# A change to a kernel

A Trainium2 kernel in raw Bass. Each change is traced through the code before it is run; then its result is given, and at the end why.

## The inputs

From the reference program:

~~~python
kernel_name = 'mk_gnn_resnorm_d1_gnn_r32_3bf533'
~~~

The reference program's inputs, by name, type and shape:

~~~text
x: float32 [3125, 128]
src: int32 [100000]
dst: int32 [100000]
edge_type_8: int32 [100000]
node_type_8: int32 [3125]
L0_gnn_Wk: float32 [2, 8, 128, 128]
L0_gnn_Wq: float32 [2, 8, 128, 128]
L0_gnn_Wv: float32 [2, 8, 128, 128]
L0_gnn_Wa: float32 [2, 8, 128, 128]
L0_gnn_pri: float32 [2, 8, 8]
L0_gnn_Watt: float32 [2, 8, 8, 16, 16]
L0_gnn_Wmsg: float32 [2, 8, 8, 16, 16]
L0_gnn_skip: float32 [2, 8]
L0_gnn_ln_g: float32 [2, 128]
L0_gnn_ln_b: float32 [2, 128]
L0_gnn_Wff: float32 [128, 128]
L0_gnn_bff: float32 [128]
~~~

## The kernel

This version passes the check below. Parts that the changes do not touch are left out, as marked.

~~~python
from contextlib import ExitStack, contextmanager
import numpy as np
import concourse.bass as bass
from concourse import mybir
F32 = mybir.dt.float32
BF16 = mybir.dt.bfloat16
I32 = mybir.dt.int32
ALU = mybir.AluOpType
ACT = mybir.ActivationFunctionType
AX = mybir.AxisListType
ds = bass.ds
P = 128
NODES, HID = 3125, 128
EDGES = 100000
HEADS, HS = 8, 16
TYPES, RELS, LAYERS = 8, 8, 2
EPS = 1e-5
NP = 125
NT = NODES // NP
BT = 5
NBATCH = NT // BT
BN = BT * NP
KEY_CUT = 3 * NP
EP = 125
EC = EDGES // EP
EB = 4
# ... lines 27 to 34 left out
HALF = TILES // 2
# ... lines 36 to 38 left out
LO = 64
HI = -(-NODES // LO)
CHUNK = 50
CHUNK_PAIRS = EC // CHUNK // 2
LINE = 2 * HID
# ... lines 44 to 47 left out
class Steps:
    def __init__(self, engine, sem):
        self.engine, self.sem, self.count, self.steps = engine, sem, 0, 0
# ... lines 51 to 56 left out
    def chained(self, instruction):
        self.step(instruction)
        self.wait()
    @contextmanager
    def loop(self, trips, steps_each):
        start, steps = self.count, self.steps
        with self.engine.Fori(0, trips) as i:
            self.count = start + i * steps_each
            yield i
        assert self.steps - steps == steps_each, self.steps - steps
        self.count = start + trips * steps_each
START, DMA_START = 1, 16
# ... lines 69 to 71 left out
    def take(self, shape, dt=F32, rows=P):
        count = int(np.prod(shape))
        words = -(-count * (2 if dt == BF16 else 4) // 64) * 16
        ap = self.whole[0:rows, self.used:self.used + words]
        self.used += words
        if dt != F32:
            ap = ap.bitcast(dt)
        ap = ap[:, 0:count]
        if len(shape) > 1:
            names = "abcd"[:len(shape)]
            ap = ap.rearrange(f"p ({' '.join(names)}) -> p {' '.join(names)}", **dict(zip(names, shape)))
        return ap
def build(nc, x, src, dst, etype, ntype, Wk, Wq, Wv, Wa, pri, Watt, Wmsg, skip, ln_g, ln_b, Wff, bff, out):
    ctx = ExitStack()
    with ctx:
        def sb(name, shape, dt=F32):
            return ctx.enter_context(nc.sbuf_tensor(name, shape, dt))
        def sem(name):
            return ctx.enter_context(nc.semaphore(name))
# ... lines 91 to 101 left out
        ident = sb("ident", [P, P])
        zeros = sb("zeros", [P, P])
        primer = sb("primer", [1, BT + 4, 16])
        before = sb("before", [HI, HI])
# ... lines 106 to 112 left out
        emb = sb("emb", [NP, NT, HID])
# ... lines 114 to 118 left out
        skip_sig = sb("skip_sig", [P, TYPES])
# ... lines 120 to 124 left out
        wff = sb("wff", [P, HID])
        bff_row = sb("bff_row", [P, HID])
# ... lines 127 to 134 left out
        current = sb("current", [NP, BT, HID])
        emb_t = sb("emb_t", [P, BN])
# ... lines 137 to 139 left out
        area = sb("area", [P, 12288])
        lines_arena = Arena(lines[:, :, :, :].rearrange("p a b c -> p (a b c)"))
        scratch_arena = Arena(scratch[:, :])
        area_arena = Arena(area[:, :])
# ... lines 144 to 152 left out
        area_arena.used = 0
# ... lines 154 to 173 left out
        table_rows = [area_arena.take([RELS, LINE], F32, NP) for _ in range(BT)]
        query_out = area_arena.take([BT, HID], F32, NP)
        area_arena.used = 0
        last_rows = area_arena.take([BT, OUT_LINE], F32, NP)
        den_inv = area_arena.take([BT, HEADS], F32, NP)
        agg = area_arena.take([BT, HID], F32, NP)
        gate = area_arena.take([BT, HID], F32, NP)
        mixed = area_arena.take([BT, HID], F32, NP)
        squares = area_arena.take([BT, HID], F32, NP)
# ... lines 183 to 188 stand in the diff
        row_info = [area_arena.take([2, GR]) for _ in range(2)]
        spread = area_arena.take([ROW_TILES, P])
        score = [area_arena.take([ROW_TILES, EB, HEADS]) for _ in range(2)]
        row_max = [area_arena.take([ROW_TILES, HEADS]) for _ in range(2)]
        row_den = [area_arena.take([ROW_TILES, HEADS]) for _ in range(2)]
        prob = [area_arena.take([ROW_TILES, EB, HEADS]) for _ in range(2)]
        max_wide = area_arena.take([ROW_TILES, HEADS, HS])
        den_wide = area_arena.take([ROW_TILES, HEADS, HS])
        run_max = [area_arena.take([GR + 1]) for _ in range(2)]
        factor = area_arena.take([2, GR])
        scaled = area_arena.take([2, GR])
        run_sum = [area_arena.take([2, GR]) for _ in range(2)]
        out_rows = [sb(f"out_rows{u}", [P, ROW_TILES, OUT_LINE]) for u in range(2)]
        ps = ctx.enter_context(nc.psum_tensor("ps", [P, 8, 512], F32))
# ... lines 203 to 215 left out
        s_hist = [sem(f"histogram_chunk{u}") for u in range(2)]
# ... lines 217 to 232 left out
        s_blk_used = [sem(f"blocks_used{u}") for u in range(2)]
        s_rel = sem("relation_matrices_ready")
        s_et = sem("embedding_transposed")
        s_etc = sem("embedding_copied")
        s_mask = sem("masked_ready")
# ... lines 238 to 240 left out
        s_q = sem("queries_ready")
        s_qc = sem("queries_copied")
        s_q_out = sem("queries_out")
        s_tk = sem("key_lines_ready")
        s_tv = sem("value_lines_ready")
        s_tkc = sem("key_lines_copied")
        s_tvc = sem("value_lines_copied")
# ... lines 248 to 254 left out
        s_rq = sem("row_queries_ready")
        s_prod = sem("products_ready")
# ... lines 257 to 266 left out
        s_half_used = [sem(f"values_summed{k}") for k in range(2)]
        s_mt = sem("maximum_transposed")
        s_ut = sem("row_totals_transposed")
        s_run = sem("running_maximum_ready")
        s_grow = sem("growth_started")
        s_fac_in = sem("factor_exponents_ready")
        s_fac = sem("factors_ready")
        s_scaled = sem("totals_scaled")
        s_sums = sem("running_sums_ready")
        s_back = sem("rows_transposed_back")
        s_row = sem("rows_copied")
        s_row_out = [sem(f"rows_out{u}") for u in range(2)]
        s_li = sem("last_indices_ready")
        s_lr_in = sem("last_rows_in")
        s_ag = sem("aggregates_ready")
        s_at = sem("aggregates_transposed")
# ... lines 283 to 288 stand in the diff
        s_cur = sem("batch_copied")
        s_emb = sem("embedding_ready")
        s_skip = sem("skip_exponentials_ready")
        s_gain = sem("gain_applied")
        s_ht = sem("head_transposed")
        s_htc = sem("head_copied")
        s_hy = sem("head_ready")
        s_xa = sem("input_again")
        s_var2 = sem("final_variance_ready")
        s_sd2 = sem("final_deviation_ready")
        s_res = sem("result_ready")
        s_out = sem("result_out")
        N_CONST = 10
        BLK_LOADS = 4
        NODE_LOADS = 3 + 3 * HEADS
        block = ctx.enter_context(nc.Block())
        def part_uses(u):
# ... lines 306 to 312 stand in the diff
            for t, a in ((dst_i, dst), (src_i, src), (ety_i, etype)):
                sp.dma_start(t, a.rearrange("(p c) -> p c", p=EP)).then_inc(s_edges_in, 16)
            sp.dma_start(emb[:, :, :], x.rearrange("(t p) d -> p t d", p=NP)).then_inc(s_emb_in, 16)
            type_int = masked[:, :, :].rearrange("p a b -> p (a b)")[:, 0:NODES].bitcast(I32)
            for t, a in ((type_int, ntype.partition_broadcast(P)),
                         (type_col[:, :], ntype.rearrange("(t p) -> p t", p=NP)),
                         (wff[:, :], Wff), (bff_row[:, :], bff.partition_broadcast(P))):
                with nc.allow_non_contiguous_dma("types of the nodes"):
# ... lines 321 to 330 left out
            def output_weights(l):
                if l > 0:
                    sp.wait_ge(s_emb, START + NBATCH * l)
# ... lines 334 to 336 left out
                sp.dma_start(skip_sig[:, :], skip[l].partition_broadcast(P)).then_inc(s_late_in, 16)
# ... lines 338 to 343 left out
            sp.dma_start(markers.rearrange("(p k r) c -> p k (r c)", p=P, k=4),
                         zeros[:, 0:RC // 2].bitcast(I32).unsqueeze(1).broadcast_to([P, 4, RC // 2])).then_inc(s_zero_out, 16)
# ... lines 346 to 362 left out
            def node_stores(l):
                with sp.Fori(0, NBATCH) as b:
                    for j in range(BT):
                        sp.wait_ge(s_tkc, START + (l * NBATCH + b) * BT + (j + 1))
                        sp.wait_ge(s_tvc, START + (l * NBATCH + b) * BT + (j + 1))
                        sp.dma_start(line_table.rearrange("(t p r) c -> t p (r c)", p=NP, r=RELS)[ds(b * BT + j, 1)].rearrange("o p c -> p (o c)"),
                                     table_rows[j].rearrange("p r c -> p (r c)")).then_inc(s_t_out[j], 16)
                    sp.wait_ge(s_qc, START + l * NBATCH + b + 1)
                    sp.dma_start(query_table[0:NODES, :].rearrange("(t p) d -> p t d", p=NP)[:, ds(b * BT, BT), :],
                                 query_out).then_inc(s_q_out, 16)
            def edge_loads(l, g, half, u, first):
                if not first:
                    sp.wait_ge(s_prod, START + l * GROUPS + g - 1)
                sp.dma_start(slot_idx[u][:, :], codes[:, ds(g * SLOTS, SLOTS)]).then_inc(s_idx_in[u], 16)
                if not first:
                    sp.wait_ge(s_rq, START + l * GROUPS + g - 1)
                    sp.wait_ge(s_fac_in, START + l * GROUPS + g - 1)
                for t in range(ROW_TILES):
                    node = sp.value_load(first_nodes[0:1, ds(g * ROW_TILES + t, 1)], min_val=0, max_val=NODES - 1)
                    sp.dma_start(window[u][:, t, :], query_table[ds(node, P), :]).then_inc(s_win_in[u], 16)
                sp.dma_start(row_info[u], row_node.rearrange("k (g r) -> g k r", r=GR)[ds(g, 1)].rearrange("o k r -> (o k) r").partition_broadcast(P)).then_inc(s_ri_in[u], 16)
            for l in range(LAYERS):
                node_stores(l)
                sp.wait_ge(s_q_out, DMA_START + 16 * NBATCH * (l + 1))
                sp.wait_ge(s_pad_out, 16)
                for j in range(BT):
                    sp.wait_ge(s_t_out[j], DMA_START + 16 * NBATCH * (l + 1))
                if l == 0:
                    sp.wait_ge(s_rows_in, 16 * BLK_LOADS)
                    for u in range(2):
                        sp.wait_ge(s_blk_used[u], START + NBATCH)
# ... lines 394 to 401 left out
            with sp.Fori(0, NBATCH) as b:
                sp.wait_ge(s_res, START + b)
                sp.wait_ge(s_lr_in, 16 * BT * (NBATCH * (LAYERS - 1) + b + 1))
                sp.dma_start(x_again, x.rearrange("(t p) d -> p t d", p=NP)[:, ds(b * BT, BT), :]).then_inc(s_xa, 16)
# ... lines 406 to 409 left out
        def _(pool):
            own = Steps(pool, s_pool)
# ... lines 412 to 438 left out
            with pool.Fori(0, NBATCH) as b:
                for u in range(2):
                    pool.wait_ge(s_blk_used[u], START + b)
                    pool.tensor_copy(block_idx[u], block_of[:, ds((2 * b + u) * PART, PART)]).then_inc(s_blk_idx[u], 1)
# ... lines 443 to 448 left out
            def gathers(l, g, half, u, first):
                pool.wait_ge(s_idx_in[u], 16 * (l * part_uses(u) + half + 1))
                for k in range(SLOTS):
                    if k in (0, SLOTS // 2):
                        if not first:
                            pool.wait_ge(s_half_used[k * 2 // SLOTS], START + l * GROUPS + g - 1)
# ... lines 455 to 458 left out
            for l in range(LAYERS):
                for j in range(BT):
                    pool.wait_ge(s_t_out[j], DMA_START + 16 * NBATCH * (l + 1))
# ... lines 462 to 465 left out
                for u in range(2):
                    pool.wait_ge(s_row_out[u], DMA_START + 16 * (l + 1) * part_uses(u))
                with pool.Fori(0, NBATCH) as b:
                    pool.wait_ge(s_ag, START + l * NBATCH + b)
                    pool.tensor_copy(last_idx[:, :], info[:, ds(b * BT, BT), 3]).then_inc(s_li, 1)
                    pool.wait_ge(s_li, l * NBATCH + b + 1)
# ... lines 472 to 477 left out
        def _(pe):
            def bank(k, rows, a, b):
                return ps[0:rows, k, a:b]
            def wide(k, rows, a, b):
                return bank(k + a // 512, rows, a % 512, (b - 1) % 512 + 1)
# ... lines 483 to 486 left out
            with pe.Fori(0, CHUNK_PAIRS) as i:
                for u in range(2):
                    pe.wait_ge(s_hot[u], i + 1)
                    for c in range(CHUNK):
                        mm = pe.matmul(bank(0, HI, 0, LO), onehot_hi[u][:, c, :], onehot_lo[u][:, c, :],
                                       start=False, stop=False, skip_group_check=True)
                    mm.then_inc(s_hist[u], 1)
# ... lines 494 to 498 left out
            pe.transpose(bank(2, 2, 0, P), last_col, ident[:, :]).then_inc(s_pe_idx, 1)
            pe.wait_ge(s_idx_vec, 4)
            pe.transpose(bank(3, P, 0, 2), prior_row, ident[0:2, 0:2]).then_inc(s_pe_idx, 1)
            pe.wait_ge(s_rows_in, 16 * BLK_LOADS)
            for k in range(2):
                for h in range(2):
                    mm = pe.transpose(bank(4 + k, P, h * HALF, (h + 1) * HALF), tile_rows[:, k, h, :], ident[0:HALF, 0:HALF])
            pe.matmul(bank(6, P, 0, TILES), ones_row[:, :], base_row, start=True, stop=True).then_inc(s_pe_idx, 1)
            def transposed(source, ready):
                for j in range(BT):
                    mm = pe.transpose(wide(0, P, j * P, j * P + NP), source[:, j, :], ident[0:NP, 0:NP])
                mm.then_inc(ready, 1)
            def node_stage(l):
                pe.wait_ge(s_rel, l + 2)
# ... lines 513 to 523 stand in the diff
                    for k in range(2):
                        for part, (lo, hi) in enumerate(((0, KEY_CUT), (KEY_CUT, BN))):
                            for t in range(TYPES):
                                mm = pe.matmul(bank(2 + 2 * k + part, P, 0, hi - lo), weights[:, t, k, :], masked[:, t, lo:hi],
                                               start=(t == 0), stop=(t == TYPES - 1))
                        mm.then_inc(s_kt, 1)
                    pe.wait_ge(s_qc, START + n)
                    for j in range(BT):
                        for t in range(TYPES):
# ... lines 533 to 538 stand in the diff
                            pe.wait_ge(copied, START + n * BT + j)
                            for half in range(2):
# ... lines 541 to 546 stand in the diff
                pe.wait_ge(s_prod, START + l * GROUPS + g)
                for t in range(ROW_TILES):
                    mm = pe.matmul(bank(0, P, t * P, (t + 1) * P), spread[:, t, :], window[u][:, t, :], start=True, stop=True)
                mm.then_inc(s_rq, 1)
            def transposes(l, g, u, first):
                G = l * GROUPS + g
                pe.wait_ge(s_maxw, G + 1)
                if not first:
                    pe.wait_ge(s_fac_in, START + G)
                for t in range(ROW_TILES):
                    mm = pe.transpose(bank(5, P, t * P, (t + 1) * P), max_wide[:, t, :, :].rearrange("p h c -> p (h c)"), ident[:, :])
                mm.then_inc(s_mt, 1)
                if not first:
                    pe.wait_ge(s_scaled, START + G - 1)
                for half in range(2):
                    pe.wait_ge(s_pv, 2 * G + half + 1)
                    for t in range(half * ROW_TILES // 2, (half + 1) * ROW_TILES // 2):
                        for k in range(EB):
                            mm = pe.matmul(bank(1 + 2 * u, P, t * P, (t + 1) * P), lines[:, u, t * EB + k, HID:LINE], ident[:, :],
                                           start=(k == 0), stop=(k == EB - 1))
                    mm.then_inc(s_half_used[half], 1)
                pe.wait_ge(s_denw, G + 1)
                for t in range(ROW_TILES):
                    mm = pe.transpose(bank(2 + 2 * u, P, t * P, (t + 1) * P), den_wide[:, t, :, :].rearrange("p h c -> p (h c)"), ident[:, :])
                mm.then_inc(s_ut, 1)
            def back(l, g, u, first):
                G = l * GROUPS + g
                pe.wait_ge(s_sums, START + 2 * G + 2)
                if not first:
                    pe.wait_ge(s_row, START + G)
                for t in range(ROW_TILES):
                    pe.transpose(bank(6, P, t * P, (t + 1) * P), run_sum[u][:, 0, t * P:(t + 1) * P], ident[:, :])
                for t in range(ROW_TILES):
                    mm = pe.matmul(bank(7, P, t * HEADS, (t + 1) * HEADS), run_sum[u][:, 1, t * P:(t + 1) * P], head_pick[:, :], start=True, stop=True)
                mm.then_inc(s_back, 1)
            def edge_stage(l):
                pe.wait_ge(s_tkc, START + NT * (l + 1))
                pe.wait_ge(s_tvc, START + NT * (l + 1))
                pe.wait_ge(s_qc, START + NBATCH * (l + 1))
# ... lines 586 to 588 left out
                with pe.Fori(0, PAIRS - 1) as i:
# ... lines 590 to 594 left out
                transposes(l, GROUPS - 2, 1, False)
                back(l, GROUPS - 3, 0, False)
                transposes(l, GROUPS - 1, 0, False)
                back(l, GROUPS - 2, 1, False)
                back(l, GROUPS - 1, 0, False)
            def output_stage(l):
# ... lines 601 to 626 stand in the diff
                output_stage(l)
        @block.scalar
        def _(act):
            copy = ACT.Copy
            def copied_wide(dst_ap, k, rows, width, done):
                src_ap = ps[0:rows, k:k + 2, :].rearrange("p a c -> p (a c)")[:, 0:BT * P].rearrange("p (t c) -> p t c", t=BT)
                act.activation(dst_ap, src_ap[:, :, 0:width], copy).then_inc(done, 1)
            def node_stage(l):
# ... lines 635 to 647 stand in the diff
                        act.wait_ge(s_kt, 2 * n + k + 1)
                        act.activation(kv_t[:, k, 0:KEY_CUT], ps[:, 2 + 2 * k, 0:KEY_CUT], copy)
                        act.activation(kv_t[:, k, KEY_CUT:BN], ps[:, 3 + 2 * k, 0:BN - KEY_CUT], copy).then_inc(s_ktc, 1)
# ... lines 651 to 661 stand in the diff
                act.activation(prob[u], score[u], ACT.Exp).then_inc(s_prob, 1)
                act.wait_ge(s_max, G + 1)
                if not first:
                    act.wait_ge(s_mt, START + G)
                act.activation(max_wide, row_max[u].unsqueeze(3).broadcast_to([P, ROW_TILES, HEADS, HS]), copy).then_inc(s_maxw, 1)
            def factors(l, g):
                G = l * GROUPS + g
                act.wait_ge(s_fac_in, START + G + 1)
                act.activation(factor, factor, ACT.Exp).then_inc(s_fac, 1)
            def sums_widened(l, g, u, first):
                G = l * GROUPS + g
                act.wait_ge(s_den, G + 1)
                if not first:
                    act.wait_ge(s_ut, START + G)
                act.activation(den_wide, row_den[u].unsqueeze(3).broadcast_to([P, ROW_TILES, HEADS, HS]), copy).then_inc(s_denw, 1)
            def rows_stored(l, g, half, u):
                G = l * GROUPS + g
                act.wait_ge(s_back, START + G + 1)
                act.wait_ge(s_row_out[u], DMA_START + 16 * (l * part_uses(u) + half))
                act.activation(out_rows[u][:, :, 0:HID], ps[:, 6, :].rearrange("p (t d) -> p t d", t=ROW_TILES), copy)
                act.activation(out_rows[u][:, :, HID:OUT_LINE],
                               ps[:, 7, 0:ROW_TILES * HEADS].rearrange("p (t d) -> p t d", t=ROW_TILES), copy).then_inc(s_row, 1)
                act.wait_ge(s_row, START + G + 1)
                act.dma_start(row_table.rearrange("(g t p) c -> g p t c", t=ROW_TILES, p=P)[ds(g, 1)].rearrange("o p t c -> (o p) t c"),
                              out_rows[u][:, :, :]).then_inc(s_row_out[u], 16)
            def edge_stage(l):
# ... lines 688 to 693 left out
                with act.Fori(0, PAIRS - 1) as i:
# ... lines 695 to 699 left out
                factors(l, GROUPS - 2)
                exponentials(l, GROUPS - 1, 0, False)
                sums_widened(l, GROUPS - 1, 0, False)
                rows_stored(l, GROUPS - 2, PAIRS - 1, 1)
                factors(l, GROUPS - 1)
                rows_stored(l, GROUPS - 1, PAIRS, 0)
# ... lines 706 to 726 stand in the diff
                output_stage(l)
        @block.vector
        def _(dve):
            own = Steps(dve, s_dve)
            chained = own.chained
# ... lines 732 to 741 left out
            dve.scalar_tensor_tensor(out=blk[:, :, 0:EB], in0=blocks4(src_i), scalar=float(RELS), in1=blocks4(ety_i),
                                     op0=ALU.mult, op1=ALU.add).then_inc(s_blocks_ready, 1)
# ... lines 744 to 750 left out
            with dve.Fori(0, CHUNK_PAIRS) as i:
                for u in range(2):
                    dve.wait_ge(s_hist[u], START + i)
                    for digits, iota, hot, n in ((dst_hi, iota_hi, onehot_hi[u], HI), (dst_lo, iota_lo, onehot_lo[u], LO)):
                        ins = dve.tensor_tensor(hot, digits[:, ds((2 * i + u) * CHUNK, CHUNK)].unsqueeze(2).broadcast_to([EP, CHUNK, n]),
                                                iota[0:EP, :].unsqueeze(1).broadcast_to([EP, CHUNK, n]), ALU.is_equal)
                    ins.then_inc(s_hot[u], 1)
# ... lines 758 to 784 left out
            for k in range(2):
                own.step(dve.tensor_tensor_scan(held[:, k, :], mark[:, k, :], mark[:, k, :], 0.0, ALU.max, ALU.max))
            own.wait()
# ... lines 788 to 790 left out
            chained(dve.tensor_copy(last_row[:, 1:P + 1], ps[0:2, 2, 0:P]))
            dve.tensor_tensor_scan(prior_row, last_row[:, 0:P], last_row[:, 0:P], 0.0, ALU.max, ALU.max).then_inc(s_idx_vec, 1)
            dve.wait_ge(s_pe_idx, 5)
            chained(dve.tensor_copy(prior_col, ps[:, 3, 0:2]))
            for k in range(2):
                own.step(dve.tensor_scalar(held[:, k, :], held[:, k, :], prior_col[:, k:k + 1], None, ALU.max))
            own.wait()
            dve.tensor_scalar(row_out[:, 0, :], held[:, 0, :], -1.0, None, ALU.add).then_inc(s_rows_ready, 1)
            dve.tensor_scalar(row_out[:, 1, :], mark[:, 0, :], 0.0, RESET, ALU.is_gt, ALU.mult).then_inc(s_rows_ready, 1)
            chained(dve.tensor_tensor(row_out[:, 2, :], row_iota[:, :], held[:, 1, :], ALU.subtract))
            dve.tensor_scalar(row_out[:, 2, :], row_out[:, 2, :], float(BLOCKS - 1), None, ALU.min).then_inc(s_rows_ready, 1)
            dve.tensor_copy(node_int, row_out[:, 0, :]).then_inc(s_rows_ready, 1)
            dve.wait_ge(s_pe_idx, 6)
            dve.tensor_copy(block_of[:, :], ps[:, 5, 0:TILES]).then_inc(s_block_of, 1)
# ... lines 805 to 815 stand in the diff
                dve.wait_ge(s_blk_in[u], 16 * PART * (b + 1))
                dve.wait_ge(s_blk_used[u], START + b)
                dve.tensor_copy(codes[:, slots].rearrange("p (t k) -> p t k", k=EB), block_in[u][:, :, 0:EB])
                chained(dve.tensor_tensor(slot_ok[u], block_in[u][:, :, EB:2 * EB], node_of[:, tiles].unsqueeze(2).broadcast_to([P, PART, EB]), ALU.is_equal))
                dve.tensor_scalar(limit[:, slots], slot_ok[u].rearrange("p t k -> p (t k)"), 2 * OFF, -OFF, ALU.mult, ALU.add).then_inc(s_blk_used[u], 1)
            def node_stage(l):
                dve.wait_ge(s_weights_in, 16 * NODE_LOADS * (l + 1))
# ... lines 823 to 840 stand in the diff
                dve.wait_ge(s_rq, START + G)
                for t in range(ROW_TILES):
                    ins = dve.tensor_scalar(spread[:, t, :], row_info[u][:, 0, t * P:(t + 1) * P],
                                            tile_base[:, ds(g * ROW_TILES + t, 1)], None, ALU.is_equal)
                ins.then_inc(s_spread, 1)
            def scores(l, g, half, u):
# ... lines 847 to 849 left out
                dve.wait_ge(s_rq, START + G + 1)
                dve.tensor_tensor(keys.rearrange("p (t k) d -> p t k d", k=EB), keys.rearrange("p (t k) d -> p t k d", k=EB),
                                  ps[:, 0, :].rearrange("p (t d) -> p t d", d=HID).unsqueeze(2).broadcast_to([P, ROW_TILES, EB, HID]),
                                  ALU.mult).then_inc(s_prod, 1)
                dve.wait_ge(s_prod, START + G + 1)
                flat = score[u].rearrange("p t k h -> p (t k) h")
                dve.tensor_reduce(flat, keys.rearrange("p s (h c) -> p s h c", c=HS), AX.X, ALU.add).then_inc(s_sum, 1)
                dve.wait_ge(s_sum, G + 1)
                dve.tensor_tensor(flat, flat, limit[:, ds(g * SLOTS, SLOTS)].unsqueeze(2).broadcast_to([P, SLOTS, HEADS]),
# ... lines 859 to 866 left out
            def running_max(l, g, u, first):
                G = l * GROUPS + g
                peak = run_max[u]
                dve.wait_ge(s_mt, START + G + 1)
                if first:
                    dve.memset(peak[:, 0:1], 0.0).then_inc(s_run, 1)
                    dve.tensor_tensor_scan(peak[:, 1:GR + 1], row_info[u][:, 1, :], ps[:, 5, :], 0.0, ALU.add, ALU.max).then_inc(s_run, 1)
                else:
                    dve.wait_ge(s_run, 2 * G)
                    dve.tensor_copy(peak[:, 0:1], run_max[1 - u][:, GR:GR + 1]).then_inc(s_run, 1)
                    dve.tensor_tensor_scan(peak[:, 1:GR + 1], row_info[u][:, 1, :], ps[:, 5, :], run_max[1 - u][:, GR:GR + 1],
                                           ALU.add, ALU.max).then_inc(s_run, 1)
                dve.wait_ge(s_run, 2 * G + 2)
                dve.wait_ge(s_sums, START + 2 * G)
                dve.tensor_tensor(factor[:, 0, :], peak[:, 0:GR], row_info[u][:, 1, :], ALU.add).then_inc(s_grow, 1)
                dve.tensor_tensor(factor[:, 1, :], ps[:, 5, :], peak[:, 1:GR + 1], ALU.subtract)
                dve.wait_ge(s_grow, G + 1)
                dve.tensor_tensor(factor[:, 0, :], factor[:, 0, :], peak[:, 1:GR + 1], ALU.subtract).then_inc(s_fac_in, 1)
            def weighted(l, g, u):
                G = l * GROUPS + g
                dve.wait_ge(s_prob, G + 1)
                dve.tensor_reduce(row_den[u], prob[u].rearrange("p t k h -> p t h k"), AX.X, ALU.add).then_inc(s_den, 1)
                for half in range(2):
                    part = slice(half * SLOTS // 2, (half + 1) * SLOTS // 2)
                    values = lines[:, u, part, HID:LINE].rearrange("p s (h c) -> p s h c", c=HS)
                    dve.tensor_tensor(values, values, prob[u].rearrange("p t k h -> p (t k) h")[:, part, :].unsqueeze(3)
                                      .broadcast_to([P, SLOTS // 2, HEADS, HS]), ALU.mult).then_inc(s_pv, 1)
            def running_sums(l, g, u, first):
                G = l * GROUPS + g
                dve.wait_ge(s_fac, G + 1)
                dve.wait_ge(s_ut, START + G + 1)
                dve.tensor_tensor(scaled, ps[:, 1 + 2 * u:3 + 2 * u, :], factor[:, 1:2, :].broadcast_to([P, 2, GR]), ALU.mult).then_inc(s_scaled, 1)
                dve.wait_ge(s_scaled, START + G + 1)
                if not first:
                    dve.wait_ge(s_back, START + G - 1)
                    dve.wait_ge(s_sums, START + 2 * G)
                for k in range(2):
                    dve.tensor_tensor_scan(run_sum[u][:, k, :], factor[:, 0, :], scaled[:, k, :],
                                           0.0 if first else run_sum[1 - u][:, k, GR - 1:GR], ALU.mult, ALU.add).then_inc(s_sums, 1)
            def edge_stage(l):
                def turn(g, half, u):
                    spreads(l, g, half, u)
                    weighted(l, g - 1, 1 - u)
                    running_sums(l, g - 2, u, False)
                    running_max(l, g - 1, 1 - u, False)
                    scores(l, g, half, u)
# ... lines 913 to 923 left out
                with dve.Fori(0, PAIRS - 1) as i:
                    turn(3 + 2 * i, i + 1, 1)
                    turn(4 + 2 * i, i + 2, 0)
# ... lines 927 to 930 left out
            def mean_free(t, inv):
                def per_tile(k):
                    return stats[:, k, :].unsqueeze(2).broadcast_to([NP, BT, HID])
                chained(dve.tensor_reduce(stats[:, 0, :], t, AX.X, ALU.add))
                chained(dve.tensor_scalar(stats[:, 0, :], stats[:, 0, :], 1.0 / HID, None, ALU.mult))
                chained(dve.tensor_tensor(t, t, per_tile(0), ALU.subtract))
                chained(dve.tensor_tensor(squares, t, t, ALU.mult))
                chained(dve.tensor_reduce(stats[:, 1, :], squares, AX.X, ALU.add))
                dve.tensor_scalar(stats[:, 2, :], stats[:, 1, :], 1.0 / HID, EPS, ALU.mult, ALU.add).then_inc(inv, 1)
# ... lines 940 to 968 stand in the diff
                    mean_free(mixed, s_var)
                    dve.wait_ge(s_sd, n + 1)
                    chained(dve.reciprocal(stats[:, 3, :], stats[:, 3, :]))
# ... lines 972 to 989 stand in the diff
                output_stage(l)
_INS = ["x", "src", "dst", "edge_type_8", "node_type_8", "L0_gnn_Wk", "L0_gnn_Wq", "L0_gnn_Wv", "L0_gnn_Wa", "L0_gnn_pri",
        "L0_gnn_Watt", "L0_gnn_Wmsg", "L0_gnn_skip", "L0_gnn_ln_g", "L0_gnn_ln_b", "L0_gnn_Wff", "L0_gnn_bff"]
def kernel(**inputs):
    import concourse.bacc as _bacc
# ... lines 995 to 1004 left out
~~~

## The check

Each version is built for the chip and then run in the instruction-level simulator with its race detector on. The run must end, and the outputs must be finite and agree with the reference within bounds. A version can fail by a data race, a semaphore race, a deadlock, NaN or inf, wrong values, a read of memory that it has not written, or a refusal by the build. The simulator fills memory that was never written with NaN and refuses most reads of bytes that still belong to an earlier tile.

## Change 1, to the kernel above

~~~diff
--- before.py
+++ after.py
@@ -183,6 +183,7 @@
         stats = area_arena.take([4, BT], F32, NP)
         x_again = area_arena.take([BT, HID], F32, NP)
         result = area_arena.take([BT, HID], F32, NP)
+        head_t = area_arena.take([BN])
         area_arena.used = 0
         slot_idx = [sb(f"slot_idx{u}", [P, SLOTS], I32) for u in range(2)]
         window = [area_arena.take([ROW_TILES, HID]) for _ in range(2)]
@@ -283,6 +284,8 @@
         s_atc = sem("aggregates_copied")
         s_am = sem("masked_aggregates_ready")
         s_y = sem("outputs_ready")
+        s_yu = sem("outputs_used")
+        s_hu = sem("head_used")
         s_ye = sem("output_exponentials_ready")
         s_var = sem("variance_ready")
         s_sd = sem("deviation_ready")
@@ -306,7 +309,7 @@
             return PAIRS + 1 if u == 0 else PAIRS
         @block.sync
         def _(sp):
-            for s in (*s_half_used, *s_hist, *s_blk_used, s_etc, s_tkc, s_tvc, s_qc, s_mask, s_tk, s_tv, s_et, s_q, s_rq, s_fac_in, s_ut, s_scaled, s_back, s_row, s_res, s_ag, s_emb, s_sums, s_prod, s_mt):
+            for s in (*s_half_used, *s_hist, *s_blk_used, s_etc, s_tkc, s_tvc, s_qc, s_mask, s_tk, s_tv, s_et, s_q, s_rq, s_fac_in, s_ut, s_scaled, s_back, s_row, s_res, s_ag, s_emb, s_sums, s_prod, s_mt, s_at, s_atc, s_am, s_yu, s_hu, s_htc, s_hy):
                 sp.sem_inc(s, START)
             for k, s in enumerate((*s_t_out, s_q_out, *s_row_out, s_out)):
                 sp.dma_start(primer[:, k, :], x[0:1, 0:16]).then_inc(s, DMA_START)
@@ -513,11 +516,13 @@
                 pe.wait_ge(s_weights_in, 16 * NODE_LOADS * (l + 1))
                 if l == 0:
                     pe.wait_ge(s_block_of, 3)
-                with pe.Fori(0, NBATCH) as b:
+                def batch_transposed(b):
                     n = l * NBATCH + b
                     pe.wait_ge(s_etc, START + n)
                     pe.wait_ge(s_cur, n + 1)
                     transposed(current, s_et)
+                def turn(b, more):
+                    n = l * NBATCH + b
                     pe.wait_ge(s_mask, START + n + 1)
                     pe.wait_ge(s_tkc, START + n * BT)
                     pe.wait_ge(s_tvc, START + n * BT)
@@ -533,6 +538,8 @@
                             mm = pe.matmul(wide(6, NP, j * HID, (j + 1) * HID), masked[:, t, j * NP:(j + 1) * NP], weights[:, t, 2, :],
                                            start=(t == 0), stop=(t == TYPES - 1))
                     mm.then_inc(s_q, 1)
+                    if more:
+                        batch_transposed(b + 1)
                     pe.wait_ge(s_ktc, 2 * n + 2)
                     for j in range(BT):
                         for k, (ready, copied) in enumerate(((s_tk, s_tkc), (s_tv, s_tvc))):
@@ -541,6 +548,10 @@
                                 mm = pe.matmul(bank(2 + 2 * k + half, NP, 0, 512), kv_t[:, k, j * NP:(j + 1) * NP],
                                                rel_mats[:, k, half * 4:half * 4 + 4, :].rearrange("p r d -> p (r d)"), start=True, stop=True)
                             mm.then_inc(ready, 1)
+                batch_transposed(0)
+                with pe.Fori(0, NBATCH - 1) as b:
+                    turn(b, True)
+                turn(NBATCH - 1, False)
             def row_queries(l, g, half, u):
                 pe.wait_ge(s_win_in[u], 16 * ROW_TILES * (l * part_uses(u) + half + 1))
                 pe.wait_ge(s_spread, l * GROUPS + g + 1)
@@ -601,26 +612,52 @@
                 last = l == LAYERS - 1
                 pe.wait_ge(s_row, START + GROUPS * (l + 1))
                 pe.wait_ge(s_late_in, 16 * 4 * (l + 1))
-                with pe.Fori(0, NBATCH) as b:
+                def aggregates(b):
                     n = l * NBATCH + b
                     pe.wait_ge(s_ag, START + n + 1)
-                    pe.wait_ge(s_emb, START + n)
-                    if last:
-                        pe.wait_ge(s_res, START + b)
+                    pe.wait_ge(s_atc, START + n)
                     transposed(agg, s_at)
-                    pe.wait_ge(s_am, n + 1)
+                def outputs(b):
+                    n = l * NBATCH + b
+                    pe.wait_ge(s_am, START + n + 1)
+                    pe.wait_ge(s_yu, START + n)
                     for j in range(BT):
                         for t in range(TYPES):
                             mm = pe.matmul(wide(2, NP, j * HID, (j + 1) * HID), masked[:, t, j * NP:(j + 1) * NP], weights[:, t, 3, :],
                                            start=(t == 0), stop=(t == TYPES - 1))
                     mm.then_inc(s_y, 1)
-                    if last:
-                        pe.wait_ge(s_emb, START + n + 1)
-                        transposed(current, s_ht)
-                        pe.wait_ge(s_htc, b + 1)
-                        for j in range(BT):
-                            mm = pe.matmul(wide(4, NP, j * HID, (j + 1) * HID), emb_t[:, j * NP:(j + 1) * NP], wff[:, :], start=True, stop=True)
-                        mm.then_inc(s_hy, 1)
+                def head_transposed(b):
+                    pe.wait_ge(s_emb, START + l * NBATCH + b + 1)
+                    pe.wait_ge(s_htc, START + b)
+                    for j in range(BT):
+                        mm = pe.transpose(wide(6, P, j * P, j * P + NP), current[:, j, :], ident[0:NP, 0:NP])
+                    mm.then_inc(s_ht, 1)
+                def head(b):
+                    pe.wait_ge(s_htc, START + b + 1)
+                    pe.wait_ge(s_hu, START + b)
+                    for j in range(BT):
+                        mm = pe.matmul(wide(4, NP, j * HID, (j + 1) * HID), head_t[:, j * NP:(j + 1) * NP], wff[:, :], start=True, stop=True)
+                    mm.then_inc(s_hy, 1)
+                def turn(b, head_before=last):
+                    if head_before:
+                        head_transposed(b - 1)
+                    if not (isinstance(b, int) and b + 2 >= NBATCH):
+                        aggregates(b + 2)
+                    if head_before:
+                        head(b - 1)
+                    if not (isinstance(b, int) and b + 1 >= NBATCH):
+                        outputs(b + 1)
+                aggregates(0)
+                aggregates(1)
+                outputs(0)
+                turn(0, False)
+                with pe.Fori(0, NBATCH - 3) as b:
+                    turn(b + 1)
+                turn(NBATCH - 2)
+                turn(NBATCH - 1)
+                if last:
+                    head_transposed(NBATCH - 1)
+                    head(NBATCH - 1)
             for l in range(LAYERS):
                 node_stage(l)
                 edge_stage(l)
@@ -635,13 +672,19 @@
                 if l == 0:
                     act.wait_ge(s_emb_in, 16)
                 act.wait_ge(s_emb, START + NBATCH * l)
-                with act.Fori(0, NBATCH) as b:
+                def batch_copied(b):
                     n = l * NBATCH + b
                     act.wait_ge(s_et, START + n)
                     act.activation(current[:, :, :], emb[:, ds(b * BT, BT), :], copy).then_inc(s_cur, 1)
+                def transposes_copied(b):
+                    n = l * NBATCH + b
                     act.wait_ge(s_et, START + n + 1)
                     act.wait_ge(s_mask, START + n)
                     copied_wide(emb_t[:, :].rearrange("p (t c) -> p t c", t=BT), 0, P, NP, s_etc)
+                def turn(b, more):
+                    n = l * NBATCH + b
+                    if more:
+                        batch_copied(b + 1)
                     act.wait_ge(s_tk, START + n * BT)
                     act.wait_ge(s_tv, START + n * BT)
                     for k in range(2):
@@ -651,11 +694,18 @@
                     act.wait_ge(s_q, START + n + 1)
                     act.wait_ge(s_q_out, DMA_START + 16 * n)
                     copied_wide(query_out, 6, NP, HID, s_qc)
+                    if more:
+                        transposes_copied(b + 1)
                     for j in range(BT):
                         act.wait_ge(s_tk, START + n * BT + j + 1)
                         act.wait_ge(s_t_out[j], DMA_START + 16 * n)
                         act.activation(table_rows[j][:, :, 0:HID], ps[0:NP, 2:4, :].rearrange("p a (r d) -> p (a r) d", d=HID),
                                        copy).then_inc(s_tkc, 1)
+                batch_copied(0)
+                transposes_copied(0)
+                with act.Fori(0, NBATCH - 1) as b:
+                    turn(b, True)
+                turn(NBATCH - 1, False)
             def exponentials(l, g, u, first):
                 G = l * GROUPS + g
                 act.wait_ge(s_diff, G + 1)
@@ -706,21 +756,45 @@
             def output_stage(l):
                 last = l == LAYERS - 1
                 act.wait_ge(s_late_in, 16 * 4 * (l + 1))
-                act.activation(skip_sig[:, :], skip_sig[:, :], ACT.Exp, scale=-1.0).then_inc(s_skip, 1)
-                with act.Fori(0, NBATCH) as b:
-                    n = l * NBATCH + b
-                    act.wait_ge(s_at, n + 1)
+                act.activation(skip_sig[:, :], skip_sig[:, :], ACT.Sigmoid).then_inc(s_skip, 1)
+                def aggregates(b):
+                    n = l * NBATCH + b
+                    act.wait_ge(s_at, START + n + 1)
+                    act.wait_ge(s_am, START + n)
                     copied_wide(emb_t[:, :].rearrange("p (t c) -> p t c", t=BT), 0, P, NP, s_atc)
+                def gates(b):
+                    n = l * NBATCH + b
                     act.wait_ge(s_y, n + 1)
+                    act.wait_ge(s_yu, START + n)
                     act.activation(gate, ps[0:NP, 2:4, :].rearrange("p a c -> p (a c)")[:, 0:BT * HID].rearrange("p (t c) -> p t c", t=BT),
-                                   ACT.Exp, scale=-1.0).then_inc(s_ye, 1)
-                    act.wait_ge(s_var, n + 1)
+                                   ACT.Sigmoid).then_inc(s_ye, 1)
+                def head_copied(b):
+                    act.wait_ge(s_ht, b + 1)
+                    act.wait_ge(s_hy, START + b)
+                    copied_wide(head_t[:, :].rearrange("p (t c) -> p t c", t=BT), 6, P, NP, s_htc)
+                def root_of_result(b):
+                    act.wait_ge(s_var2, b + 1)
+                    act.activation(stats[:, 3, :], stats[:, 2, :], ACT.Sqrt).then_inc(s_sd2, 1)
+                def turn(b, head_before=last):
+                    if head_before:
+                        head_copied(b - 1)
+                    gates(b)
+                    if not (isinstance(b, int) and b + 2 >= NBATCH):
+                        aggregates(b + 2)
+                    if head_before:
+                        root_of_result(b - 1)
+                    act.wait_ge(s_var, l * NBATCH + b + 1)
                     act.activation(stats[:, 3, :], stats[:, 2, :], ACT.Sqrt).then_inc(s_sd, 1)
-                    if last:
-                        act.wait_ge(s_ht, b + 1)
-                        copied_wide(emb_t[:, :].rearrange("p (t c) -> p t c", t=BT), 0, P, NP, s_htc)
-                        act.wait_ge(s_var2, b + 1)
-                        act.activation(stats[:, 3, :], stats[:, 2, :], ACT.Sqrt).then_inc(s_sd2, 1)
+                aggregates(0)
+                aggregates(1)
+                turn(0, False)
+                with act.Fori(0, NBATCH - 3) as b:
+                    turn(b + 1)
+                turn(NBATCH - 2)
+                turn(NBATCH - 1)
+                if last:
+                    head_copied(NBATCH - 1)
+                    root_of_result(NBATCH - 1)
             for l in range(LAYERS):
                 node_stage(l)
                 edge_stage(l)
@@ -805,11 +879,11 @@
             dve.tensor_copy(node_of[:, :], ps[:, 4, 0:TILES]).then_inc(s_block_of, 1)
             dve.tensor_scalar(tile_base[:, :], ps[:, 6, 0:TILES], part_index[:, 0:1], None, ALU.add).then_inc(s_block_of, 1)
             dve.wait_ge(s_block_of, 3)
-            def masks(b, done):
-                for t in range(TYPES):
+            def masks(b, types=range(TYPES)):
+                for t in types:
                     ins = dve.scalar_tensor_tensor(out=masked[:, t, :], in0=type_row[:, ds(b * BN, BN)], scalar=float(t),
                                                    in1=emb_t[:, :], op0=ALU.is_equal, op1=ALU.mult)
-                ins.then_inc(done, 1)
+                return ins
             def slot_part(b, u):
                 tiles = ds((2 * b + u) * PART, PART)
                 slots = ds((2 * b + u) * PART * EB, PART * EB)
@@ -823,18 +897,28 @@
                 chained(dve.tensor_scalar(pri_scale[:, :], pri_scale[:, :], float(HS) ** -0.5, None, ALU.mult))
                 dve.tensor_tensor(rel_mats[:, 0, :, :], rel_mats[:, 0, :, :],
                                   pri_scale[:, :].unsqueeze(2).broadcast_to([P, RELS, HID]), ALU.mult).then_inc(s_rel, 1)
-                with own.loop(NBATCH, 2 if l == 0 else 0) as b:
-                    n = l * NBATCH + b
-                    dve.wait_ge(s_etc, START + n + 1)
-                    dve.wait_ge(s_q, START + n)
-                    masks(b, s_mask)
+                def turn(b, more):
+                    n = l * NBATCH + b
+                    if more:
+                        dve.wait_ge(s_etc, START + n + 2)
+                        dve.wait_ge(s_q, START + n + 1)
                     for j in range(BT):
+                        if more and 2 * j < TYPES:
+                            ins = masks(b + 1, (2 * j, 2 * j + 1))
+                            if 2 * j + 2 == TYPES:
+                                ins.then_inc(s_mask, 1)
                         dve.wait_ge(s_tv, START + n * BT + j + 1)
                         dve.wait_ge(s_t_out[j], DMA_START + 16 * n)
                         dve.tensor_copy(table_rows[j][:, :, HID:LINE], ps[0:NP, 4:6, :].rearrange("p a (r d) -> p (a r) d", d=HID)).then_inc(s_tvc, 1)
                     if l == 0:
                         for u in range(2):
                             slot_part(b, u)
+                dve.wait_ge(s_etc, START + l * NBATCH + 1)
+                dve.wait_ge(s_q, START + l * NBATCH)
+                masks(0).then_inc(s_mask, 1)
+                with own.loop(NBATCH - 1, 2 if l == 0 else 0) as b:
+                    turn(b, True)
+                turn(NBATCH - 1, False)
             def spreads(l, g, half, u):
                 G = l * GROUPS + g
                 dve.wait_ge(s_ri_in[u], 16 * (l * part_uses(u) + half + 1))
@@ -940,29 +1024,51 @@
             def output_stage(l):
                 last = l == LAYERS - 1
                 dve.wait_ge(s_skip, l + 1)
-                chained(dve.tensor_scalar(skip_sig[:, :], skip_sig[:, :], 1.0, None, ALU.add))
-                chained(dve.reciprocal(skip_sig[:, :], skip_sig[:, :]))
                 chained(dve.tensor_scalar(alpha[:, :], type_col_f[:, :], 0.0, skip_sig[0:NP, 0:1], ALU.is_equal, ALU.mult))
                 for t in range(1, TYPES):
                     chained(dve.tensor_scalar(alpha_part[:, :], type_col_f[:, :], float(t), skip_sig[0:NP, t:t + 1], ALU.is_equal, ALU.mult))
                     chained(dve.tensor_tensor(alpha[:, :], alpha[:, :], alpha_part[:, :], ALU.add))
-                with own.loop(NBATCH, 23 if last else 15) as b:
-                    n = l * NBATCH + b
-                    rows_now = emb[:, ds(b * BT, BT), :]
+                def aggregates(b):
+                    n = l * NBATCH + b
                     dve.wait_ge(s_lr_in, 16 * BT * (n + 1))
                     chained(dve.tensor_scalar(den_inv, last_rows[:, :, HID:OUT_LINE], 1e-16, None, ALU.add))
                     chained(dve.reciprocal(den_inv, den_inv))
+                    dve.wait_ge(s_at, START + n)
                     for j in range(BT):
                         ins = dve.tensor_tensor(agg[:, j, :].rearrange("p (h c) -> p h c", c=HS), last_rows[:, j, 0:HID].rearrange("p (h c) -> p h c", c=HS),
                                                 den_inv[:, j, :].unsqueeze(2).broadcast_to([NP, HEADS, HS]), ALU.mult)
                     ins.then_inc(s_ag, 1)
-                    dve.wait_ge(s_atc, n + 1)
-                    masks(b, s_am)
+                def aggregate_masks(b):
+                    n = l * NBATCH + b
+                    dve.wait_ge(s_atc, START + n + 1)
+                    if l > 0 or not isinstance(b, int) or b > 0:
+                        dve.wait_ge(s_y, l * NBATCH + b)
+                    masks(b).then_inc(s_am, 1)
+                def result_of(b):
+                    dve.wait_ge(s_hy, START + b + 1)
+                    dve.wait_ge(s_out, DMA_START + 16 * b)
+                    h_ps = ps[0:NP, 4:6, :].rearrange("p a c -> p (a c)")[:, 0:BT * HID].rearrange("p (t c) -> p t c", t=BT)
+                    dve.tensor_tensor(result, h_ps, bff_row[0:NP, :].unsqueeze(1).broadcast_to([NP, BT, HID]), ALU.add).then_inc(s_hu, 1)
+                    dve.wait_ge(s_hu, START + b + 1)
+                    dve.wait_ge(s_xa, 16 * (b + 1))
+                    chained(dve.tensor_tensor(result, result, x_again, ALU.add))
+                    mean_free(result, s_var2)
+                    dve.wait_ge(s_sd2, b + 1)
+                    chained(dve.reciprocal(stats[:, 3, :], stats[:, 3, :]))
+                    dve.tensor_tensor(result, result, stats[:, 3, :].unsqueeze(2).broadcast_to([NP, BT, HID]), ALU.mult).then_inc(s_res, 1)
+                def turn(b, head_before=last):
+                    n = l * NBATCH + b
+                    rows_now = emb[:, ds(b * BT, BT), :]
                     dve.wait_ge(s_ye, n + 1)
-                    chained(dve.tensor_scalar(gate, gate, 1.0, None, ALU.add))
-                    chained(dve.reciprocal(gate, gate))
                     y_ps = ps[0:NP, 2:4, :].rearrange("p a c -> p (a c)")[:, 0:BT * HID].rearrange("p (t c) -> p t c", t=BT)
-                    chained(dve.tensor_tensor(mixed, y_ps, gate, ALU.mult))
+                    dve.tensor_tensor(mixed, y_ps, gate, ALU.mult).then_inc(s_yu, 1)
+                    dve.wait_ge(s_yu, START + n + 1)
+                    if not (isinstance(b, int) and b + 2 >= NBATCH):
+                        aggregates(b + 2)
+                    if not (isinstance(b, int) and b + 1 >= NBATCH):
+                        aggregate_masks(b + 1)
+                    if head_before:
+                        result_of(b - 1)
                     chained(dve.tensor_tensor(mixed, mixed, rows_now, ALU.subtract))
                     chained(dve.tensor_tensor(mixed, mixed, alpha[:, ds(b * BT, BT)].unsqueeze(2).broadcast_to([NP, BT, HID]), ALU.mult))
                     chained(dve.tensor_tensor(mixed, mixed, rows_now, ALU.add))
@@ -972,18 +1078,19 @@
                     chained(dve.tensor_tensor(mixed, mixed, stats[:, 3, :].unsqueeze(2).broadcast_to([NP, BT, HID]), ALU.mult))
                     dve.tensor_tensor(mixed, mixed, gain[0:NP, :].unsqueeze(1).broadcast_to([NP, BT, HID]), ALU.mult).then_inc(s_gain, 1)
                     dve.wait_ge(s_gain, n + 1)
+                    if head_before:
+                        dve.wait_ge(s_ht, b)
                     dve.tensor_tensor(current[:, :, :] if last else rows_now, mixed, shift[0:NP, :].unsqueeze(1).broadcast_to([NP, BT, HID]), ALU.add).then_inc(s_emb, 1)
-                    if last:
-                        dve.wait_ge(s_hy, b + 1)
-                        dve.wait_ge(s_out, DMA_START + 16 * b)
-                        h_ps = ps[0:NP, 4:6, :].rearrange("p a c -> p (a c)")[:, 0:BT * HID].rearrange("p (t c) -> p t c", t=BT)
-                        chained(dve.tensor_tensor(result, h_ps, bff_row[0:NP, :].unsqueeze(1).broadcast_to([NP, BT, HID]), ALU.add))
-                        dve.wait_ge(s_xa, 16 * (b + 1))
-                        chained(dve.tensor_tensor(result, result, x_again, ALU.add))
-                        mean_free(result, s_var2)
-                        dve.wait_ge(s_sd2, b + 1)
-                        chained(dve.reciprocal(stats[:, 3, :], stats[:, 3, :]))
-                        dve.tensor_tensor(result, result, stats[:, 3, :].unsqueeze(2).broadcast_to([NP, BT, HID]), ALU.mult).then_inc(s_res, 1)
+                aggregates(0)
+                aggregate_masks(0)
+                aggregates(1)
+                turn(0, False)
+                with own.loop(NBATCH - 3, 19 if last else 12) as b:
+                    turn(b + 1)
+                turn(NBATCH - 2)
+                turn(NBATCH - 1)
+                if last:
+                    result_of(NBATCH - 1)
             for l in range(LAYERS):
                 node_stage(l)
                 edge_stage(l)
~~~

### Trace

**Step 1. The hunks in order.**
- Arena: `head_t = area_arena.take([BN])`, 625 words on 128 partitions in the output layout of `area`.
- Semaphores: `s_yu` and `s_hu` are new. The START list gains `s_at, s_atc, s_am, s_yu, s_hu, s_htc, s_hy`.
- PE node stage: `batch_transposed(b + 1)` (banks 0, 1) moves between the query and relation matmuls of batch b. NBATCH = 25/5 = 5.
- PE output stage: split into aggregates (banks 0, 1), outputs (2, 3), head transposes (now 6, 7) and head matmuls (4, 5); the first two run ahead.
- ACT node stage: `current` and `emb_t` are filled one batch ahead.
- ACT output stage: Exp becomes Sigmoid; pieces reordered; head copy goes to `head_t`.
- DVE node stage: masks of b+1 interleaved with value copies; loop counts change.
- DVE output stage: `1 + exp` and reciprocal removed; aggregates two ahead, masks one ahead, result one behind; loop counts 19 and 12.

**Step 2. Space for head_t.** With OUT_LINE at HID+HEADS = 136 (its line is left out), the take sizes are 688 + 48 + 4·640 + 32 + 640 + 640 + 640 = 5248 words, far below 12288. `copied_wide` fills 5×125 = 625 columns on 128 partitions, exactly what `head_t[:, j * NP:(j + 1) * NP]` reads. The same words are `max_wide`/`den_wide` in the edge phase, whose PE readers finish before `s_row` reaches START+GROUPS*(l+1). PE waits for that before any head transpose, and ACT writes only after `s_ht`. No unwritten byte is read.

**Step 3. START against the waits.** `s_at`: ACT START+n+1, DVE START+n. `s_atc`: PE START+n, DVE START+n+1. `s_am`: ACT START+n, PE START+n+1. `s_htc`, `s_hy`, `s_hu` and `s_yu` carry START in all printed waits. `s_y`, `s_ht` and `s_ye` have none and are waited on as n+1 or n, b+1 or b, and n+1. The one wait of `s_y` that would be for 0 is skipped by `if l > 0 or ... b > 0`. Could an engine's own increment stand in for SP's in a wait for 1? DVE's `s_at` wait at b=0 precedes `s_ag`, which PE needs before it raises `s_at`, so no. PE's `s_hu` wait and ACT's first `s_yu` wait likewise precede what they guard.

**Step 4. Node stage, liveness.** Trip b=0, l=0. PE transposes batch 0 on `s_cur` 1; ACT copies `emb_t`; DVE does masks(0), `s_mask` = 2. PE turn(0): keys, queries (`s_q` = 2), then batch_transposed(1) needs `s_etc` 2 (present) and `s_cur` 2. ACT supplies that at the start of turn(0), `batch_copied(1)` needing `s_et` 2. ACT then copies keys and queries, and `transposes_copied(1)` needs `s_et` 3 and `s_mask` 2, both present. DVE turn(0) waits `s_etc` 3 and `s_q` 2, then interleaves. PE's relation matmul j=1 needs both copies of j=0; DVE gives its copy after two masks. Masks at j=0..3 cover types 0..7, and `s_mask` rises at j=3. No cycle. Trip 3 prepares batch 4; turn(4, False) prepares none.

**Step 5. Node stage, memory.** Does masks(1) overwrite `masked` under PE? `s_q` START+n+1 follows both key and query matmuls, and the Trainium skill's TensorE page says matmuls complete in program order. `emb_t` for b+1 waits `s_mask` START+n+1, so masks(b) has read it. Banks 0, 1 are rewritten only after `s_etc` START+n+1. `current` is overwritten after `s_et` START+n+1. Banks 2–5 wait both copy counts at n*BT. All are held by semaphores. Layer 1's first `current` and `emb_t` writes sit behind ACT's `s_emb` START+5.

**Step 6. DVE step counts.** Node loop: one `chained` per slot_part, two parts, 2 for l=0, 0 for l=1. Output, not last: aggregates 2, mixing 3, mean_free 5, reciprocal 1, product 1 = 12. Last adds x_again 1, mean_free 5, reciprocal 1 = 19. The old 15 and 23 minus the removed chained operations agree. Both assertions hold.

**Step 7. Output stage, liveness.** Prologue: DVE agg(0); PE transposes; ACT copies; DVE masks(0) then agg(1) with `s_at` START+1. PE aggregates(1) needs `s_atc` START+1; ACT aggregates(1) needs `s_am` START+1; both come. PE outputs(0), ACT gates(0), DVE turn(0): product, agg(2) on `s_at` START+2, masks(1) on `s_atc` START+2.

Turn(1), last layer: PE head_transposed(0) needs `s_emb` from DVE turn(0). ACT head_copied(0), gates(1) on outputs(1), done in PE turn(0). DVE agg(3); PE aggregates(3) needs `s_atc` of batch 2, from ACT turn(0); head(0); DVE masks(2), result_of(0) on `s_hy`. ACT aggregates(3) waits `s_am` of masks(2), issued before result_of(0), so root_of_result(0) is reached. The loop runs turns 1 and 2; turn(3) omits aggregates(5), turn(4) also omits outputs(5). The tail does head 4. Pool's gather b waits `s_ag` START+n, the aggregate before it, so running two ahead still feeds it. SP loads x_again(b) after result b-1. No cycle.

**Step 8. Output stage, memory.** Banks 0, 1: `s_atc`. Banks 2, 3: read by gates then the product; outputs(b) waits `s_yu` START+n, and the product itself waited `s_ye`, so ACT has also left. Banks 4, 5: `s_hu`. Banks 6, 7: `s_htc`; the edge stage's reader is behind `s_row`. `gate` is rewritten after `s_yu`; `agg` after `s_at`; `masked` after `s_y`; `head_t` after `s_hy` START+b; `result` after `s_out`; `current` after `s_ht` ≥ b, which is head_transposed(b-1). `last_rows` refills only after `s_ag`.

**Step 9. stats and squares, shared by two mean_free calls.** In turn(b), result_of(b-1) rewrites stats 2 after `s_sd` of b-1 was waited. ACT's root writes stats 3 after `s_var2`. The mixed mean_free rewrites stats 2 only after `s_sd2`. ACT's next Sqrt overwrites stats 3 after `s_var`, raised by a later DVE instruction than the result product reading it; the skill calls VectorE's queue strict FIFO, and chained waits lie between. ACT's own order, root(b-1) then sqrt(b), matches DVE's. Is stats 2 crossed between them? Each Sqrt waits its own semaphore, so no.

**Step 10. Values and legality.** Sigmoid equals 1/(1+exp(-x)), and the skill lists it among the ScalarE functions. `mixed` = y·sigmoid(y) as before. The DVE product has one PSUM input, the result sum likewise. fp32 PSUM reads by ACT into SBUF are legal. The product's dependent subtract is preceded by a wait on `s_yu` START+n+1, the bias sum's by `s_hu`. SP's store lines and the rest of Pool's gather are left out; they are unaltered.

**Step 11. Weighing.** No fault was found. The riskiest new access is the masks of b+1 written into `masked` while PE still works on batch b; `dve.wait_ge(s_q, START + n + 1)` closes it, and `s_y` does so in the output stage. What remains is the omitted text, such as the semaphore total. The forecast is a pass.

Verdict before the run: it passes the check (chance of passing: 88 in 100).

### Result

The version failed with a data race.

~~~text
RaceCondition: Single-core race (core 0)
WRITE(area) without proper synchronization with prior op READ(area) which is DVE instruction #1401, but this WRITE is only synchronized with DVE instructions through #1400.
Prior Instruction I-4567 : DVE TensorTensor wait:S[gain_applied]>=1 out=[dt.float32@emb_set:[[3200, 125], [1, 640]]] in=[dt.float32@area_set+2016:[[12288, 125], [1, 640]], dt.float32@shift_set:[[128, 125], [0, 5], [1, 128]]] op=AluOpType.add  update:S[embedding_ready]++1
Current Instruction I-4576 : DVE TensorTensor wait:S[output_exponentials_ready]>=R[DVE_tmp_4573] out=[dt.float32@area_set+2016:[[12288, 125], [1, 640]]] in=[dt.float32@ps_set+1024:[[4096, 125], [1, 640]], dt.float32@area_set+1376:[[12288, 125], [1, 640]]] op=AluOpType.mult  update:S[outputs_used]++1
  Fi
~~~

## Trying a fix

The prior READ is the shift add that closes turn(0) of layer 0: gain_applied>=1, input area+2016. By the takes, 688+48+640+640 = 2016 is mixed, and 1376 is gate. The current WRITE is the product of turn(1), whose only wait is s_ye. That wait leads back through gates(1) and outputs(1) to masks(1), issued before the add. So DVE is synchronized through #1400, while the add is #1401. The message is cut after "Fi". Before the change, the chained den_inv operations stood between add and product. Moving aggregates behind the product removed that wait. The repair must supply completion of the previous add before mixed is overwritten: a DVE wait for s_emb at START + n, beside s_ye, which serves every turn. The other printed DVE rewrites (den_inv, result, squares, stats, masked) already follow a chained or semaphore wait.

~~~diff
--- before.py
+++ after.py
@@ -1061,4 +1061,5 @@
                     rows_now = emb[:, ds(b * BT, BT), :]
                     dve.wait_ge(s_ye, n + 1)
+                    dve.wait_ge(s_emb, START + n)
                     y_ps = ps[0:NP, 2:4, :].rearrange("p a c -> p (a c)")[:, 0:BT * HID].rearrange("p (t c) -> p t c", t=BT)
                     dve.tensor_tensor(mixed, y_ps, gate, ALU.mult).then_inc(s_yu, 1)
~~~

The add of batch n-1 raises s_emb to START + n, so the product of batch n starts only after mixed has been read. At n = 0 the START value satisfies it; at layer 1, turn(0) waits for all five adds of layer 0. The producer is an earlier DVE instruction, so no deadlock arises, and no chained step is added, so 19 and 12 stand. A second race hidden behind the first is the main risk. Chance of passing: 88 in 100.

The patched version passed the check.

The pass confirms that this pair was the only race the check had left to report; the patched version was not run on a chip. The patch cures the fault. In the last layer it repeats an order already held. A wait for `s_emb` at START + n + 1 after the add, at the end of `turn(b)`, would serve too. The "So" in "So DVE is synchronized through #1400" does not follow from the way back to masks(1): the instruction just before the add is the product by `gain`, and `dve.wait_ge(s_gain, n + 1)` covers it.

## Why change 1 failed

The rule, from the message, is that issue order on DVE does not count; a wait or an explicit drain must cover the earlier read.

Among the things that protected `mixed` before the change were the `chained` work on `den_inv`, the two `chained` calls on `gate` just before the product, and PE's `pe.wait_ge(s_emb, START + n)` ahead of `transposed(agg, s_at)`.

Chip harm is not shown: the Trainium skill's VectorE page measures stale same-engine reads after writes, whereas this pair is a write after a read, and only the simulator's race detector reported it.

The trace in hindsight. Step 8 went wrong by omission. It listed `gate`, `agg`, `masked`, `head_t`, `result`, `current` and `last_rows`, but left out `mixed`. Steps 1 and 6 noted the removed `chained` operations only as arithmetic and counts, not as lost waits. Step 11 then reported no fault and named the masks as the riskiest access; that access is ordered, and the one on `mixed` was not.

Placing the last line of `turn(b)`, ending in `.then_inc(s_emb, 1)`, beside the first product of the next turn would have shown two DVE instructions with no wait on `s_emb` between them.

In the last layer the order does exist in print: `head_copied(b - 1)` before `gates(b)` on ACT needs `s_ht`, and PE raises that only after waiting on `s_emb`. Layer 0 skips it, because `head_before=last` is false. A check of the last layer alone would miss the fault.

Step 9's mention of "strict FIFO" for VectorE does not by itself make a later instruction wait for an earlier one to finish; its stats 3 case stands, since ACT waits on `s_var` and the `chained` waits it names lie between. The recounted sums, 5248, 12 and 19, are right.

To carry over. When a software-pipelining change moves or deletes `chained` work or a cross-engine wait in a loop turn, pair the last reader of each single-buffered tile with its first writer in the next turn, per layer, and find a wait that covers that reader, even when both are on VectorE.
